# A change to a kernel

A Trainium2 kernel in Tile. Each change is traced through the code before it is run; then its result is given, and at the end why.

## The inputs

The reference program's inputs, by name, type and shape:

~~~text
x: float32 [8192, 32]
src: int32 [262144]
dst: int32 [262144]
edge_attr_32: float32 [262144, 32]
edge_attr_4: float32 [262144, 4]
edge_type_64: int32 [262144]
edge_weight: float32 [262144]
L0_gnn_weight: float32 [64, 32, 32]
L3_gnn_W1: float32 [32, 64]
L3_gnn_b1: float32 [64]
L3_gnn_W2: float32 [64, 256]
L3_gnn_b2: float32 [256]
L3_gnn_si_w0: float32 [8, 8]
L3_gnn_si_w1: float32 [8, 8]
~~~

## The kernel

This version passes the check below. Parts that the changes do not touch are left out, as marked.

~~~python
from contextlib import ExitStack
import numpy as np
import concourse.bacc as bacc
import concourse.bass as bass
import concourse.tile as tile
from concourse import mybir
from concourse._compat import with_exitstack
from concourse.bass_utils import run_bass_kernel_spmd
from concourse.masks import make_identity
FP = mybir.dt.float32
BF = mybir.dt.bfloat16
I32 = mybir.dt.int32
AF = mybir.ActivationFunctionType
OP = mybir.AluOpType
AX = mybir.AxisListType
PSUM = bass.MemoryType.PSUM
DRAM = bass.MemoryType.DRAM
P = 128
N = 8192
E = 262144
D = 32
R = 64
NB = N // P
EPS = 1e-5
ALPHA = 0.25
C110 = 1.0 / np.sqrt(3.0)
SI = 1.0 / np.sqrt(8.0)
TT = E // P
GT = 8
GG = TT // GT
WS = N // GG
WT = 32
LC = 8
NC = E // P
TG = 4
GE = TG * P
NPAD = NB * GE
NSLOT = E + NPAD
NG = NSLOT // GE
SG = 8
NSG = NG // SG
ST = SG * TG
NT = NSLOT // P
W = 40
BC = 16
CH = 64
CC = 512
NCC = P * D // CC
class Flow:
    def __init__(self, tc, engine, name):
        self.e, self.n, self.seen = engine, 0, {}
        self.sem = tc.alloc_semaphore(f"{name}_done")
    def after(self, *marks):
        for sem, n in filter(None, marks):
            if self.seen.get(id(sem), 0) < n:
                self.e.wait_ge(sem, n)
                self.seen[id(sem)] = n
        return self.e
    def mark(self, ins):
        ins.then_inc(self.sem, 1)
        self.n += 1
        self.seen_self = self.n
        return (self.sem, self.n)
class Landing:
    def __init__(self, tc, name):
        self.sem, self.n = tc.alloc_semaphore(name), 0
    def add(self, ins):
        ins.then_inc(self.sem, 16)
        self.n += 16
        return (self.sem, self.n)
    def mark(self):
        return (self.sem, self.n)
MS = 64
RG = 4
NU = N // 8
CB = 256
AW = 41200
@with_exitstack
def in_order(ctx: ExitStack, tc, x, a, w0, w1, b1, w2, si, keep):
    nc = tc.nc
    dram = ctx.enter_context(tc.tile_pool(name="fdram", bufs=1, space=DRAM))
    const = ctx.enter_context(tc.tile_pool(name="fconst", bufs=1))
    pool = ctx.enter_context(tc.tile_pool(name="fps", bufs=1, space=PSUM))
    m = {}
    m["ytab"] = dram.tile([N * R, D], FP, name="fytab")
    m["xtab"] = dram.tile([N, D], FP, name="fxtab")
    m["hist"] = dram.tile([GG + 4, 8, 16], FP, name="fhist")
    m["amat"] = dram.tile([P, NU * 512], FP, name="famat")
    m["cmat"] = dram.tile([P, NU * 512], BF, name="fcmat")
    def sb(name, shape, dt=FP):
        m[name] = const.tile(shape, dt, name="f_" + name)
    sb("x_b", [P, NB, D])
    for name, dt in (("src", I32), ("row", I32), ("rel", FP)):
        sb(name, [P, TT], dt)
    sb("ident", [P, P])
    sb("shift", [P, 10 * WS])
    sb("iota_s", [P, P])
    sb("iota_b", [P, 16], BF)
    sb("stack", [P, D])
    sb("upper", [P, P])
    sb("small", [P, 8])
    sb("lnf", [P, 3, LC * D])
    sb("lns", [P, 4, LC])
    sb("arena", [P, AW])
    m["bank"] = pool.tile([P, 8, 512], FP, name="bank")
    res = keep.tile([P, NB, D], FP, name="x_a")
    m["x_a"] = res
    bad = keep.tile([1, 1], I32, name="bad")
    with tc.tile_critical():
        raw_layers(tc, x, a, w0, w1, b1, w2, si, m, bad)
    return res, bad
def raw_layers(tc, x, a, w0, w1, b1, w2, si, m, bad):
    nc = tc.nc
    PE, V, A, G, S = (Flow(tc, e, n) for e, n in ((nc.tensor, "pe"), (nc.vector, "dve"), (nc.scalar, "act"),
                                                  (nc.gpsimd, "pool"), (nc.sync, "sp")))
    bank, arena = m["bank"], m["arena"]
    x_a, x_b, src, row, rel = (m[k] for k in ("x_a", "x_b", "src", "row", "rel"))
    ident, shift, stack, small = (m[k] for k in ("ident", "shift", "stack", "small"))
    iota_s = m["iota_s"]
    ytab, xtab, hist, amat, cmat = (m[k] for k in ("ytab", "xtab", "hist", "amat", "cmat"))
    class Carve:
        def __init__(self, at=0):
            self.at = at
        def __call__(self, *shape, dt=FP, parts=P):
            n = int(np.prod(shape))
            words = n if dt != BF else n // 2
            v = arena[:parts, self.at:self.at + words]
            if dt != FP:
                v = v.bitcast(dt)
            self.at += words
            assert self.at <= AW, self.at
            if len(shape) == 2:
                v = v.rearrange("p (a b) -> p a b", b=shape[1])
            elif len(shape) == 3:
                v = v.rearrange("p (a b c) -> p a b c", b=shape[1], c=shape[2])
            elif len(shape) == 4:
                v = v.rearrange("p (a b c d) -> p a b c d", b=shape[1], c=shape[2], d=shape[3])
            return v
    def load(q, sem, dest, source):
        return Landing(tc, sem).add(q.e.dma_start(dest, source))
    def now(f):
        return (f.sem, f.n)
    def own(f, ins):
        mk = f.mark(ins)
        f.after(mk)
        return mk
    cut = Carve()
    meta_l = cut(P, 32, dt=BF)
    meta_k = cut(P, 32, dt=BF)
    meta_w = cut(P, 32)
    oh_l = cut(2, 16, P)
    oh_k = cut(2, 16, 2, 64)
    st_a = cut(2, 4, 2, 256)
    st_c = cut(2, 4, 2, 256, dt=BF)
    xg = cut(4, WT, D)
    oh = cut(4, GT, P, dt=BF)
    xp = cut(4, GT, 3, D, dt=BF)
    xr = cut(2, GT * D)
    win = cut(GG, D)
    end0 = cut.at
    cut = Carve(8192)
    rg = cut(64, MS, 3)
    rgi = rg.rearrange("p a b c -> p (a b c)").bitcast(I32).rearrange("p (a b c) -> p a b c", b=MS, c=3)
    cut = Carve(8192)
    nxt = cut(TT, dt=I32)
    base = cut(GG, GT, dt=I32)
    cut = Carve()
    oh_lo = cut(16 * GT, 16, 16, dt=BF)
    oh_hi = [cut(8 * GT, 16, 8, dt=BF)]
    dg = cut
    dg4, pre, idx, idx2 = dg(4, 64), dg(2, 64), dg(64, dt=I32), dg(64, dt=I32)
    NY = 5
    ys = cut(NY, 4, 512)
    w0_s = cut(R * D)
    xT = cut(NB // 4, P)
    oh_hi.append(cut(8 * GT, 16, 8, dt=BF))
    mask = cut(16, 16)
    c16 = cut(16, 16)
    ev = cut(2, 16, 16)
    z = cut(64, parts=8)
    node = cut(64)
    digits = x_b.rearrange("p d f -> p (d f)")
    hi_b = digits[:, 0:TT // 2].bitcast(BF)
    lo_b = digits[:, TT // 2:TT].bitcast(BF)
    iota = bank[:, 7, 0:P]
    w_ps = bank[:, 7, P:2 * P]
    x_ps = bank[:, 7, 2 * P:2 * P + GT * D]
    dsti = rel.bitcast(I32)
    x_in = load(A, "ld_xt", xT.rearrange("p j n -> p (j n)"), a["xT"])
    w_ld = Landing(tc, "ld_w0")
    for q in range(4):
        w_in = w_ld.add(S.e.dma_start(w0_s[q * D:(q + 1) * D, :], w0))
# ... lines 193 to 210 left out
    own(G, G.e.affine_select(out=mask, in_=mask, compare_op=OP.is_ge, fill=0.0, base=0,
                             pattern=[[0, 16], [-8, 16]], channel_multiplier=1))
# ... lines 213 to 228 left out
    def beginnings():
        bf, xi = base.rearrange("p g t -> p (g t)"), x_a.rearrange("p d f -> p (d f)").bitcast(I32)
        V.after(dst_in, g2)
        own(V, V.e.tensor_tensor(bf, dsti, bf, op=OP.subtract))
        own(V, V.e.tensor_scalar(xi, bf, 15, None, op0=OP.bitwise_and))
        own(V, V.e.tensor_copy(lo_b.rearrange("p (n t g) -> p n t g", t=GT, g=16),
                               xi.rearrange("p (n g t) -> p n t g", t=GT, g=16)))
        own(V, V.e.tensor_scalar(xi, bf, 4, None, op0=OP.arith_shift_right))
# ... lines 237 to 239 left out
        own(V, V.e.tensor_tensor(nxt, dsti, nxt, op=OP.is_gt))
# ... lines 241 to 249 left out
        S.after(zm)
        h_ld = Landing(tc, "st_hist")
        for g in (0, GG + 2):
            h_ld.add(S.e.dma_start(hist[g:g + 2].rearrange("g h c -> (g h) c"), z[0:8, 0:32].rearrange("p (h c) -> p h c", c=16)))
# ... lines 254 to 293 left out
        pm = PE.mark(PE.e.matmul(bank[:, 6, 0:1], upper, pre[:, f, 63:64], start=True, stop=True))
# ... lines 295 to 322 left out
        pm = PE.mark(PE.e.matmul(bank[0:1, 6, 8:9], ok[:, 3:4], small[:, 1:2], start=True, stop=True))
        V.after(pm)
        own(V, V.e.tensor_copy(bad, bank[0:1, 6, 8:9]))
    def indirect(dest, table, ix):
        return G.e.indirect_dma_start(out=dest, out_offset=None, in_=table,
                                      in_offset=bass.IndirectOffsetOnAxis(ap=ix, axis=0))
# ... lines 329 to 334 left out
    for j in range(NB // 4):
        for c in range(4):
# ... lines 337 to 340 left out
            for h in range(2):
# ... lines 342 to 348 left out
                Q = A if busy or h == 0 else V
# ... lines 350 to 358 left out
    TP = 8
    g_ld = [[Landing(tc, f"gath{k}_{n}") for n in range(WT // TP)] for k in range(4)]
    LAG = 2
# ... lines 362 to 381 left out
    ln_last = [None]
    def normalize(l, c, acc, pm, x_in, x_out, x3=None):
        ds = slice(c * LC, (c + 1) * LC)
        y, yc, sq = (lnf[:, k].rearrange("p (d f) -> p d f", f=D) for k in range(3))
        V.after(pm, ln_last[0])
        read = own(V, V.e.tensor_add(y, acc.rearrange("p (d f) -> p d f", f=D), x_in[:, ds, :]))
        own(V, V.e.tensor_reduce(lns[:, 0], y, AX.X, OP.add))
        own(V, V.e.tensor_scalar(lns[:, 1], lns[:, 0], 1.0 / D, None, op0=OP.mult))
        vm = V.mark(V.e.tensor_sub(yc, y, lns[:, 1, :, None].to_broadcast([P, LC, D])))
        A.after(vm)
        V.after(A.mark(A.e.activation(sq, yc, AF.Square)))
        A.after(V.mark(V.e.tensor_reduce(lns[:, 2], sq, AX.X, OP.add)))
        V.after(A.mark(A.e.activation(lns[:, 0], lns[:, 2], AF.Sqrt, bias=eps, scale=1.0 / D)))
        own(V, V.e.reciprocal(lns[:, 3], lns[:, 0]))
        xo = x_out[:, ds, :]
        ln_last[0] = V.mark(V.e.tensor_tensor(xo, yc, lns[:, 3, :, None].to_broadcast([P, LC, D]), op=OP.mult))
        if x3 is not None:
            r1, r2 = y, sq
            V.after(ln_last[0])
            own(V, V.e.tensor_copy(x3[:, ds, 0:D], xo))
            own(V, V.e.tensor_sub(r1, xo, x3[:, ds, 0:D]))
            own(V, V.e.tensor_copy(x3[:, ds, D:2 * D], r1))
            own(V, V.e.tensor_sub(r2, r1, x3[:, ds, D:2 * D]))
            ln_last[0] = V.mark(V.e.tensor_copy(x3[:, ds, 2 * D:], r2))
        if l == 2:
            S.after(ln_last[0])
            x_st.add(S.e.dma_start(xtab.rearrange("(d p) f -> p d f", p=P)[:, ds, :], xo))
        return read
    def windows(c, acc, free):
        d0 = c * LC
        todo = []
# ... lines 413 to 428 left out
    def ready(c):
        return min(GG, 4 * (LC * (c + 1) - 1) + 5)
    def one_hot(o, t, n):
        return V.e.tensor_tensor(o, iota[:, None, :].to_broadcast([P, n, P]),
                                 rel[:, t:t + n, None].to_broadcast([P, n, P]), op=OP.is_equal)
# ... lines 434 to 440 left out
        V.e.tensor_scalar(holdi, srci, 7, None, op0=OP.arith_shift_right)
        own(V, V.e.tensor_tensor(key, key, node[:, :, None].to_broadcast([P, 64, MS]), op=OP.subtract))
        own(V, V.e.tensor_scalar(key, key, 0.0, 1000.0, op0=OP.not_equal, op1=OP.mult))
        own(V, V.e.tensor_scalar(srci, srci, 127, None, op0=OP.bitwise_and))
# ... lines 445 to 448 left out
        free = [None] * 4
# ... lines 450 to 470 left out
    def matrices(i):
        b, pp, k0 = i % 2, i // 2, 16 * (i % 2)
        WB = 8
# ... lines 474 to 486 left out
        for q in range(4):
            bk = [2 + (2 * units[0] + h) % 5 for h in range(2)]
            PE.after(*(bank_free[b5] for b5 in bk))
            for j in range(4):
                for h in range(2):
                    hs_ = slice(64 * h, 64 * h + 64)
                    ins = PE.e.matmul(bank[:, bk[h], :].rearrange("p (c s j) -> p c s j", s=64, j=4)[:, :, :, j],
                                      oh_l[hs_, b, 4 * q + j, :], oh_k[hs_, b, 4 * q + j], start=True, stop=True)
            pm = PE.mark(ins)
            A.after(pm, st_ld[b].mark() if q == 0 and st_ld[b].n else None)
            for h in range(2):
                A.e.activation(st_c[:, b, q, h], bank[:, bk[h], 0:256], AF.Copy)
                bank_free[bk[h]] = am = A.mark(A.e.activation(st_a[:, b, q, h], bank[:, bk[h], 256:512], AF.Copy))
            units[0] += 1
        oh_used[b] = pm
        S.after(am)
        st_ld[b].add(S.e.dma_start(amat[:, 2048 * i:2048 * (i + 1)], st_a[:, b].rearrange("p u h c -> p (u h c)")))
        st_ld[b].add(S.e.dma_start(cmat[:, 2048 * i:2048 * (i + 1)], st_c[:, b].rearrange("p u h c -> p (u h c)")))
    NS = TT // WT
    NO = 4
# ... lines 507 to 511 left out
    FIRST = 8
# ... lines 513 to 515 left out
    AHEAD = 12
# ... lines 517 to 520 left out
    def fetch_rows(g, h, let):
        if g < GG:
            G.after(let)
            gathers(ytab, row, g * GT // WT, g * GT % WT + h * GT // 2, GT // 2)
            if h == 1:
                landed[g] = under_way[-1]
    def parts(g):
        k, t0, u = g * GT // WT % 4, g * GT % WT, g % 4
        xv = xg[:, k, t0:t0 + GT, :].rearrange("p t f -> p (t f)")
        r = xr[:, g % 2]
        pi = x_ps.bitcast(I32)
        part = [xp[:, u, :, c, :] for c in range(3)]
        tf = lambda v: v.rearrange("p (t f) -> p t f", f=D)
        V.after(landed[g], prev_parts[0])
        own(V, V.e.tensor_scalar(pi, xv.bitcast(I32), upper16, None, op0=OP.bitwise_and))
        V.e.tensor_copy(part[0], tf(x_ps))
        taken[k][g % 4] = own(V, V.e.tensor_tensor(r, xv, x_ps, op=OP.subtract))
        own(V, V.e.tensor_scalar(pi, r.bitcast(I32), upper16, None, op0=OP.bitwise_and))
        V.e.tensor_copy(part[1], tf(x_ps))
        prev_parts[0] = V.mark(V.e.tensor_tensor(part[2], tf(r), tf(x_ps), op=OP.subtract))
        return prev_parts[0]
    def bank_out(n):
        V.after(sums_of[per * n + per - 1])
        agg_free[n % 2] = vm = V.mark(V.e.tensor_reduce(
            win[:, per * n:per * (n + 1), :], bank[:, n % 2, 0:per * 3 * D].rearrange("p (g c f) -> p g f c", c=3, f=D),
            AX.X, OP.add))
        return vm
    prev_parts = [None]
    for g in range(AHEAD):
        for h in range(2):
            fetch_rows(g, h, None)
    for g in range(GG + 2):
        if g >= 2 and (g - 2) % per == per - 1:
            vm = bank_out((g - 2) // per)
            while done < NB // LC and ready(done) <= g - 1:
                acc = bank[:, (g - 2) // per % 2, 0:LC * D]
                agg_free[(g - 2) // per % 2] = vm = normalize(0, done, acc, windows(done, acc, (vm,)), x_a, x_b)
                done += 1
        if g >= GG:
# ... lines 560 to 573 left out
        if g >= FIRST:
            upto = min(CB, (g - FIRST + 1) * CB // (GG - FIRST - 4))
            while made < upto:
                matrices(made)
                made += 1
                last_made = (now(PE), now(V))
        fetch_rows(g + AHEAD, 1, now(PE))
    stored = [ld.mark() for ld in st_ld]
    cut = Carve()
    buf = [cut(16384), cut(16384)]
    x3 = cut(NB, 3 * D, dt=BF)
    sums = cut(2, 512)
    TOP = cut.at
    si_s, sis = cut(P), cut(P)
    z = cut(NB, D)
    zx = cut(2, P)
    end = (now(PE), now(V), now(A), *stored)
    V.after(now(PE), now(A))
    A.after(now(PE), now(V))
    buf_free = [None, None]
    m_ld = [Landing(tc, f"ld_m{k}") for k in range(2)]
    seq = [(1, c) for c in range(32)] + [(2, c) for c in range(16)]
    land = {}
    def bring(n):
        if n < len(seq):
            l, c = seq[n]
            b = n % 2
            S.after(*(last_made if n == 0 else end if n == 1 else (buf_free[b],)))
            if l == 1:
                land[n] = m_ld[b].add(S.e.dma_start(buf[b], amat[:, c * 16384:(c + 1) * 16384]))
            else:
                land[n] = m_ld[b].add(S.e.dma_start(buf[b].bitcast(BF), cmat[:, c * 32768:(c + 1) * 32768]))
    bring(0)
    bring(1)
    PE.after(ln_last[0])
    sum_bank = [None, None]
    sum_free = [None, None]
    out_free = [None, None]
    pend = None
    outs = [0]
    zm = V.mark(V.e.memset(si_s, 0.0))
    S.after(zm)
    si_ld = Landing(tc, "ld_si")
    for q in range(4):
        si_in = si_ld.add(S.e.dma_start(si_s[q * D:(q + 1) * D, q * D:(q + 1) * D], si))
    zf = [None, None]
    own_part = [None]
    def self_part(j):
        xv = x_b[:, 4 * j:4 * j + 4, :].rearrange("p d f -> p (d f)")
        u = j % 2
        if j == 0:
            V.after(si_in)
            own_part[0] = V.mark(V.e.tensor_scalar(sis, si_s, float(SI), None, op0=OP.mult))
        PE.after(ln_last[0], zf[u], own_part[0])
        tm = PE.mark(PE.e.transpose(bank[:, 4 + u, 0:P], xv, ident))
        A.after(tm)
        PE.after(A.mark(A.e.activation(zx[:, u], bank[:, 4 + u, 0:P], AF.Copy)), zf[1 - u])
        V.after(PE.mark(PE.e.matmul(bank[:, 6, 0:P], zx[:, u], sis, start=True, stop=True)))
        zf[u] = V.mark(V.e.tensor_add(z[:, 4 * j:4 * j + 4, :].rearrange("p d f -> p (d f)"), bank[:, 6, 0:P], xv))
    def turn(l, c, n, am):
        nb = 2 if l == 1 else 4
        kk = 128 if l == 1 else 96
        o = outs[0] % 2
        d0 = c * nb % LC
        PE.after(am, out_free[o] if d0 == 0 else None)
        for d in range(nb):
            ins = PE.e.matmul(bank[:, 2 + o, (d0 + d) * D:(d0 + d + 1) * D], sums[0:kk, n % 2, d * P:(d + 1) * P],
                              stack[0:kk, :], start=True, stop=True)
        sum_free[n % 2] = pm = PE.mark(ins)
        if d0 + nb == LC:
            out_free[o] = normalize(l, c * nb // LC, bank[:, 2 + o, 0:LC * D], pm, x_b if l == 1 else x_a,
                                    x_a if l == 1 else x_b, x3 if l == 1 else None)
            outs[0] += 1
    for n, (l, c) in enumerate(seq):
        b = n % 2
        nn = 256 if l == 1 else 512
        if n == 32:
            turn(*pend)
            pend = None
            PE.after(ln_last[0])
        PE.after(land[n], sum_bank[b])
        mv = (buf[b] if l == 1 else buf[b].bitcast(BF)).rearrange("p (u h s j) -> p s u h j", h=2, s=64, j=4)
        for s in range(64):
            if l == 1:
                q = s % 4
                ins = PE.e.matmul(bank[q * D:(q + 1) * D, b, 0:256].rearrange("p (u h j) -> p u h j", h=2, j=4),
                                  x_b[:, s, :], mv[:, s], start=(s < 4), stop=(s >= 60), tile_position=(0, q * D))
            else:
                ins = PE.e.matmul(bank[0:96, b, 0:512].rearrange("p (u h j) -> p u h j", h=2, j=4),
                                  x3[:, s, :], mv[:, s], start=(s == 0), stop=(s == 63))
        buf_free[b] = pm = PE.mark(ins)
        bring(n + 2)
        kk = 128 if l == 1 else 96
        A.after(pm, sum_free[b])
        sum_bank[b] = am = A.mark(A.e.activation(
            sums[0:kk, b, 0:nn].rearrange("p (u j h) -> p u h j", h=2, j=4),
            bank[0:kk, b, 0:nn].rearrange("p (u h j) -> p u h j", h=2, j=4), AF.Copy))
        if pend:
            turn(*pend)
        if l == 2 and c >= 3 and c % 2 == 1:
            self_part(c - 3)
            self_part(c - 2)
        pend = (l, c, n, am)
    turn(*pend)
    free = [now(PE), now(V), now(A)]
    self_part(NB // 4 - 2)
    self_part(NB // 4 - 1)
    cut = Carve()
    xg = cut(4, WT, D)
    win = cut(GG, D)
    taken[:] = [[None] * (WT // TP) for _ in range(4)]
    G.after(*free)
    w1_s = cut(64)
    b1_s = cut(1)
# ... lines 688 to 695 left out
    MW = 344
    NP, NO = 6, 6
# ... lines 698 to 703 left out
    assert cut.at <= TOP
    S.after(*free)
    V.after(*free)
    c_ld = Landing(tc, "ld_c")
    for q in range(4):
        c_ld.add(S.e.dma_start(w1_s[q * D:(q + 1) * D, :], w1))
    for h in range(2):
        c_ld.add(S.e.dma_start(b1_s[64 * h:64 * h + 64], b1))
    c_in = c_ld.add(S.e.dma_start(w2_s[0:65], w2))
    for k in range(4):
        hm = V.mark(V.e.memset(hs[64:65, k], 1.0))
    e_ld = [Landing(tc, f"ld_ef{k}") for k in range(3)]
    s_ld = [Landing(tc, f"ld_sh{k}") for k in range(3)]
    ef_free, sh_free = [None] * 3, [None] * 3
    NQ = TT // 4
    G.after(x_st.mark())
    batch = {}
    def fetch(s):
        k = s % 3
        S.after(ef_free[k], sh_free[k])
        e_in = e_ld[k].add(S.e.dma_start(ef[:, k], a["ea32"][:, 2 * s:2 * s + 2, :]))
        s_in = s_ld[k].add(S.e.dma_start(sh[:, k].rearrange("p t c -> p (t c)"),
                                         a["ea4"][:, 4 * s * WT:4 * (s + 1) * WT]))
        batch[s] = dict(e=e_in, s=s_in)
    AHEAD = 8
    rows = {}
    factor = {}
    def fetch_rows(q):
        if q < NQ:
            G.after(quad.get(q - AHEAD, {}).get("w"))
            rows[q // 2] = gathers(xtab, src, q // 8, q % 8 * 4, 4)
    def factors(r):
        k, landed = rows[r]
        s, ts = r // 4, slice(r % 4 * 8, r % 4 * 8 + 8)
        b = batch[s]
        b["xg"] = k
# ... lines 740 to 744 left out
        shv = sh[:, s % 3, ts]
        V.after(landed[-1], factor.get(r - 1))
        xv = xg[:, k, ts]
        v = xv[:, :, 8:].rearrange("p t (i m) -> p t i m", m=3)
        vmk = V.mark(V.e.tensor_tensor(vs, v, shv[:, :, None, 1:4].to_broadcast([P, 8, 8, 3]), op=OP.mult))
        V.e.tensor_tensor(a0[:, u, ts, 0:8], xv[:, :, 0:8], shv[:, :, 0:1].to_broadcast([P, 8, 8]), op=OP.mult)
        V.e.tensor_tensor(vm[:, u, ts].rearrange("p t m i -> p t i m"), v,
                          shv[:, :, None, 0:1].to_broadcast([P, 8, 8, 3]), op=OP.mult)
# ... lines 753 to 758 left out
    fetch(2)
    PE.after(*free)
    A.after(*free)
    A.after(c_in, hm)
    h_free = None
    w_free = [zf[0], zf[1]]
    agg_free = [None, None]
    quad = {}
# ... lines 767 to 769 left out
    def w_bank():
        k = nxt[0] % 2
        nxt[0] += 1
        return k, bank[:, 3 + 2 * k:5 + 2 * k, :].rearrange("p b (h c) -> p (b h) c", c=256)
    def hidden(q):
        s = q // 8
        k = s % 3
        PE.after(batch[s]["e"], quad.get(q - 1, {}).get("h", h_free))
        for h in range(2):
            r = q % 4 + h
            ins = PE.e.matmul(bank[64 * h:64 * h + 64, 2, :], w1_s[r * D:(r + 1) * D, :],
                              ef[r * D:(r + 1) * D, k, (q % 8) // 4, :], start=True, stop=True,
                              tile_position=(r * D, 64 * h))
        pm = PE.mark(ins)
        if q % 8 == 6:
            ef_free[k] = pm
        for h in range(2):
            A.after(pm, quad.get(q + h - 4, {}).get("w"))
# ... lines 788 to 820 left out
        ins = None
# ... lines 822 to 877 left out
def any_order(ctx: ExitStack, tc, x, src, dst, ea32, ea4, et, ew, w0, w1, b1, w2, si, out):
    nc = tc.nc
    V, A, G, T = nc.vector, nc.scalar, nc.gpsimd, nc.tensor
    dram = ctx.enter_context(tc.tile_pool(name="dram", bufs=1, space=DRAM))
    const = ctx.enter_context(tc.tile_pool(name="const", bufs=1))
    recs = dram.tile([NSLOT, W], FP, name="recs")
    ytab = dram.tile([N * R, D], FP, name="ytab")
    xtabs = [dram.tile([N, D], FP, name=f"xtab{i}") for i in range(3)]
    parts = [dram.tile([NG, P, D], FP, name=f"parts{i}") for i in range(4)]
    ident = const.tile([P, P], FP, name="ident")
    make_identity(nc, ident)
    iota_n = const.tile([P, P], FP, name="iota_n")
    G.iota(iota_n, pattern=[[1, P]], base=0, channel_multiplier=0, allow_small_or_imprecise_dtypes=True)
    iota_p = const.tile([P, 1], FP, name="iota_p")
    G.iota(iota_p, pattern=[[0, 1]], base=0, channel_multiplier=1, allow_small_or_imprecise_dtypes=True)
    eps = const.tile([P, 1], FP, name="eps")
    V.memset(eps, EPS)
    ones_f = const.tile([P, P], FP, name="ones_f")
    V.memset(ones_f, 1.0)
    gsel = const.tile([P, 5, NB], FP, name="gsel")
    with ExitStack() as ph:
        big = ph.enter_context(tc.tile_pool(name="big", bufs=1))
        wk = ph.enter_context(tc.tile_pool(name="wk", bufs=2))
        rp = ph.enter_context(tc.tile_pool(name="rp", bufs=3))
        ps = ph.enter_context(tc.tile_pool(name="ps", bufs=1, space=PSUM))
        dst_i = big.tile([P, NC], I32, name="dst_i")
        nc.sync.dma_start(dst_i, dst.rearrange("(p c) -> p c", p=P))
        src_i = big.tile([P, NC], I32, name="src_i")
        A.dma_start(src_i, src.rearrange("(p c) -> p c", p=P))
        et_i = big.tile([P, NC], I32, name="et_i")
        A.dma_start(et_i, et.rearrange("(p c) -> p c", p=P))
        ew_s = big.tile([P, NC], FP, name="ew_s")
        nc.sync.dma_start(ew_s, ew.rearrange("(p c) -> p c", p=P))
        bk_i = big.tile([P, NC], I32, name="bk_i")
        V.tensor_scalar(bk_i, dst_i, 7, None, op0=OP.arith_shift_right)
        bk = big.tile([P, NC], BF, name="bk")
        V.tensor_copy(bk, bk_i)
        lo_i = big.tile([P, NC], I32, name="lo_i")
        V.tensor_scalar(lo_i, dst_i, 127, None, op0=OP.bitwise_and)
        cnt = big.tile([P, NB], FP, name="cnt")
        for b in range(NB):
            eq = wk.tile([P, NC], BF, name="eq")
            V.tensor_scalar(eq, bk, float(b), None, op0=OP.is_equal, op1=OP.add, accum_out=cnt[:, b:b + 1])
        upper = big.tile([P, P], FP, name="upper")
        V.tensor_scalar(upper, iota_n, iota_p, None, op0=OP.is_gt)
        upper_b = big.tile([P, P], BF, name="upper_b")
        V.tensor_copy(upper_b, upper)
        ones_b = big.tile([P, P], BF, name="ones_b")
        V.memset(ones_b, 1.0)
        def groups_of(shape, n, name):
            i = big.tile(shape, I32, name=name + "_i")
            V.tensor_scalar(i, n, float(GE - 1), None, op0=OP.add)
            j = big.tile(shape, I32, name=name + "_j")
            V.tensor_scalar(j, i, GE.bit_length() - 1, None, op0=OP.arith_shift_right)
            f = big.tile(shape, FP, name=name)
            V.tensor_copy(f, j)
            return f
        nb_ps = ps.tile([NB, P], FP, name="pa")
        T.matmul(nb_ps, cnt, ones_f, start=True, stop=True)
        pg = groups_of([NB, P], nb_ps, "pg")
        gs_ps = ps.tile([P, NB], FP, name="pa")
        T.matmul(gs_ps, pg, upper[:NB, :NB], start=True, stop=True)
        gstart = big.tile([P, NB], FP, name="gstart")
        V.tensor_copy(gstart, gs_ps)
        ge_ps = ps.tile([P, NB], FP, name="pa")
        T.matmul(ge_ps, pg, ident[:NB, :NB], start=True, stop=True)
        gend = big.tile([P, NB], FP, name="gend")
        V.tensor_add(gend, gstart, ge_ps)
        gid = big.tile([P, 5], FP, name="gid")
        G.iota(gid, pattern=[[P, 5]], base=0, channel_multiplier=1, allow_small_or_imprecise_dtypes=True)
        for c in range(5):
            lt = big.tile([P, NB], FP, name="lt")
            V.tensor_scalar(lt, gend, gid[:, c:c + 1], None, op0=OP.is_gt)
            V.scalar_tensor_tensor(gsel[:, c, :], gstart, gid[:, c:c + 1], lt, op0=OP.is_le, op1=OP.mult)
        nn_ps = ps.tile([P, 1], FP, name="pa")
        cnt2 = big.tile([P, NB, 2], FP, name="cnt2")
        V.tensor_copy(cnt2, cnt[:, :, None].to_broadcast([P, NB, 2]))
        T.matmul(nn_ps, cnt2.rearrange("p b h -> p (b h)"), ones_f[:, :1], start=True, stop=True)
        pn = big.tile([P, 2], FP, name="pn")
# ... lines 957 to 959 left out
        half = big.tile([P, NB, 2], FP, name="half")
        G.iota(half, pattern=[[2, NB], [0, 2]], base=0, channel_multiplier=0, allow_small_or_imprecise_dtypes=True)
        par_i = big.tile([P, 1], I32, name="par_i")
        G.iota(par_i, pattern=[[0, 1]], base=0, channel_multiplier=1)
        par_j = big.tile([P, 1], I32, name="par_j")
        V.tensor_scalar(par_j, par_i, 1, None, op0=OP.bitwise_and)
        par = big.tile([P, 1], FP, name="par")
        V.tensor_copy(par, par_j)
        even = big.tile([P, 1], FP, name="even")
        V.tensor_scalar(even, par, -1.0, 1.0, op0=OP.mult, op1=OP.add)
        m2 = big.tile([P, P], FP, name="m2")
        V.tensor_scalar(m2, half.rearrange("p b h -> p (b h)"), iota_p, even, op0=OP.is_gt, op1=OP.mult)
        pre_ps = ps.tile([P, 2], FP, name="pa")
        T.matmul(pre_ps, m2, pn, start=True, stop=True)
        pre = big.tile([P, 2], FP, name="pre")
        V.tensor_copy(pre, pre_ps)
        tot_ps = ps.tile([P, 1], FP, name="pa")
        T.matmul(tot_ps, even.to_broadcast([P, P]), pn[:, 0:1], start=True, stop=True)
        sc = big.tile([P, 8], FP, name="sc")
# ... lines 979 to 981 left out
        bix = big.tile([P, 1], FP, name="bix")
# ... lines 983 to 985 left out
        V.tensor_scalar(s_(4), s_(3), float(GE), s_(2), op0=OP.mult, op1=OP.add)
# ... lines 987 to 989 left out
        jv = big.tile([P, half_ge], FP, name="jv")
        G.iota(jv, pattern=[[1, half_ge]], base=0, channel_multiplier=0, allow_small_or_imprecise_dtypes=True)
        V.tensor_scalar(s_(7), par, float(half_ge), None, op0=OP.mult)
        jw = big.tile([P, half_ge], FP, name="jw")
        V.tensor_scalar(jw, jv, s_(7), None, op0=OP.add)
        used = big.tile([P, half_ge], FP, name="used")
        V.tensor_scalar(used, jw, s_(1), s_(6), op0=OP.is_lt, op1=OP.mult)
        ppos = big.tile([P, half_ge], I32, name="ppos")
        V.scalar_tensor_tensor(ppos, jw, s_(5), used, op0=OP.add, op1=OP.add)
        prec = big.tile([P, W], FP, name="prec")
        V.memset(prec, 0.0)
        V.memset(prec[:, 2:3], float(P))
        def scatter(pos, rec):
            st = G.indirect_dma_start(
                out=recs[:, :], out_offset=bass.IndirectOffsetOnAxis(ap=pos, axis=0), in_=rec, in_offset=None)
            tc.declare_no_dep(st.ins, group="recs", reason="each edge has a row of its own")
            tc.add_to_no_dep_group("recs", st.ins)
        iota_b = big.tile([P, NB, BC], BF, name="iota_b")
        G.iota(iota_b, pattern=[[1, NB], [0, BC]], base=0, channel_multiplier=0, allow_small_or_imprecise_dtypes=True)
        before = big.tile([P, BC, BC], BF, name="before")
        V.tensor_tensor(before, iota_n[:, :BC, None].to_broadcast([P, BC, BC]),
                        iota_n[:, None, :BC].to_broadcast([P, BC, BC]), op=OP.is_gt)
        w0_s = big.tile([D, R * D], FP, name="w0_s")
        nc.sync.dma_start(w0_s, w0)
        x_t = big.tile([P, NB, D], FP, name="x_t")
        A.dma_start(x_t, x.rearrange("(j p) d -> p j d", p=P))
        def table(j):
            tp = ps.tile([D, P], FP, name="pt")
            T.transpose(tp, x_t[:, j, :], ident)
            xT = wk.tile([D, P], FP, name="xT")
            A.activation(xT, tp, AF.Copy)
            yp = ps.tile([P, R * D], FP, name="py")
            for k in range(4):
                T.matmul(yp[:, k * 512:(k + 1) * 512], xT, w0_s[:, k * 512:(k + 1) * 512], start=True, stop=True)
            ys = wk.tile([P, R * D], FP, name="ys")
            A.activation(ys, yp, AF.Copy)
            nc.sync.dma_start(ytab[j * P * R:(j + 1) * P * R, :].rearrange("(p r) d -> p (r d)", p=P), ys)
        run = wk.tile([P, NB], FP, name="run")
        V.tensor_scalar(run, gstart, float(GE), None, op0=OP.mult)
        ea32_v = ea32.rearrange("(p c) d -> p c d", p=P)
        ea4_v = ea4.rearrange("(p c) d -> p c d", p=P)
        for ch in range(NC // CH):
            cs = slice(ch * CH, (ch + 1) * CH)
            e32 = rp.tile([P, CH, D], FP, name="e32", bufs=2)
            nc.sync.dma_start(e32, ea32_v[:, cs, :])
            e4 = rp.tile([P, CH, 4], FP, name="e4", bufs=2)
            A.dma_start(e4, ea4_v[:, cs, :])
            rec = rp.tile([P, CH, W], FP, name="rec")
# ... lines 1038 to 1045 left out
            pw = wk.tile([P, nk, BC, BC], BF, name="pw")
# ... lines 1047 to 1051 left out
            pos = wk.tile([P, nk, BC], FP, name="pos")
            V.tensor_reduce(pos, pw, AX.X, OP.add)
            sel = wk.tile([P, nk, BC], FP, name="sel")
            for k in range(nk):
                oh = wk.tile([P, NB, BC], BF, name="oh")
                V.tensor_tensor(oh, iota_b, bkc[:, k, None, :].to_broadcast([P, NB, BC]), op=OP.is_equal)
                s = wk.tile([P, NB], BF, name="s")
                with nc.allow_low_precision(reason="whole numbers up to 16"):
                    V.tensor_reduce(s, oh, AX.X, OP.add)
                pp = ps.tile([P, 2, NB], FP, name="pp", bufs=2)
                T.matmul(pp[:, 0], upper_b, s, start=True, stop=True)
                T.matmul(pp[:, 1], ones_b, s, start=True, stop=True)
                base = wk.tile([P, NB], FP, name="base")
                V.tensor_add(base, run, pp[:, 0])
                nrun = wk.tile([P, NB], FP, name="run")
                V.tensor_add(nrun, run, pp[:, 1])
                run = nrun
                pr = wk.tile([P, NB, BC], FP, name="pr")
                V.tensor_tensor(pr, oh, base[:, :, None].to_broadcast([P, NB, BC]), op=OP.mult)
                V.tensor_reduce(sel[:, k], pr.rearrange("p b c -> p c b"), AX.X, OP.add)
            posi = wk.tile([P, CH], I32, name="posi", bufs=3)
# ... lines 1073 to 1079 left out
    keep = ctx.enter_context(tc.tile_pool(name="keep", bufs=1))
    meta = keep.tile([P, NT, 4], FP, name="meta")
    xa = keep.tile([NB, P * D], FP, name="xa")
    xb = keep.tile([NB, P * D], FP, name="xb")
    nc.sync.dma_start(xa, x.rearrange("(b n) d -> b (n d)", b=NB))
    recs_v = recs.rearrange("(g p t) w -> p g (t w)", p=P, t=TG)
    def gather(dest, table, idx):
        G.indirect_dma_start(out=dest, out_offset=None, in_=table,
                             in_offset=bass.IndirectOffsetOnAxis(ap=idx, axis=0))
    def layer(l, table, x_in, x_out):
        with ExitStack() as ph:
            sb = ph.enter_context(tc.tile_pool(name=f"sb{l}", bufs=2))
            pst = ph.enter_context(tc.tile_pool(name=f"ps{l}", bufs=1, space=PSUM))
            if l == 3:
                w1_s = sb.tile([P, TG, 64], FP, name="w1_s", bufs=1)
# ... lines 1095 to 1097 left out
                b1_s = sb.tile([64, 1], FP, name="b1_s", bufs=1)
                nc.sync.dma_start(b1_s, b1)
                w2_s = sb.tile([65, 256], FP, name="w2_s", bufs=1)
                nc.sync.dma_start(w2_s, w2)
                hts = []
                for k in range(3):
                    h = sb.tile([65, TG, P], FP, name=f"h{k}", bufs=1)
                    V.memset(h[64:65], 1.0)
                    hts.append(h)
            for g in range(NSG):
                ts = slice(g * ST, (g + 1) * ST)
                gs = slice(g * SG, (g + 1) * SG)
                if l in (0, 3):
                    rc = sb.tile([P, ST, W], FP, name="rc", bufs=3)
# ... lines 1112 to 1114 left out
                idx = sb.tile([P, ST], I32, name="idx", bufs=3)
                V.tensor_copy(idx, meta[:, ts, 1 if l == 0 else 0])
                xg = sb.tile([P, ST, D], FP, name="xg", bufs=3)
                for t in range(ST):
                    gather(xg[:, t, :], table[:, :], idx[:, t:t + 1])
                if l == 1:
                    msg = sb.tile([P, ST, D], FP, name="msg")
# ... lines 1122 to 1126 left out
                agg = pst.tile([P, SG, D], FP, name="agg", bufs=2)
                for q in range(SG):
                    oh = sb.tile([P, TG, P], FP, name="oh", bufs=4)
# ... lines 1130 to 1134 left out
                ag = sb.tile([P, SG, D], FP, name="ag")
                A.activation(ag, agg, AF.Copy)
                A.dma_start(parts[l][gs].rearrange("g n d -> n g d"), ag)
        with ExitStack() as ph:
            sb = ph.enter_context(tc.tile_pool(name=f"ln{l}", bufs=2))
            pst = ph.enter_context(tc.tile_pool(name=f"lnps{l}", bufs=2, space=PSUM))
            pv = parts[l].rearrange("g n d -> g (n d)")
            if l == 3:
                si_s = sb.tile([P, P], FP, name="si_s", bufs=1)
# ... lines 1144 to 1146 left out
                sis = sb.tile([P, P], FP, name="sis", bufs=1)
                V.tensor_scalar(sis, si_s, float(SI), None, op0=OP.mult)
            for c in range(NCC):
                cs = slice(c * CC, (c + 1) * CC)
                nn = CC // D
                pt = sb.tile([P, 5, CC], FP, name="pt")
                nc.sync.dma_start(pt[:, 0:4, :], pv[0:4 * P, cs].rearrange("(a p) f -> p a f", p=P))
                A.dma_start(pt[0:NG - 4 * P, 4, :], pv[4 * P:, cs])
                acc = pst.tile([NB, CC], FP, name="acc")
# ... lines 1156 to 1158 left out
                y = sb.tile([NB, nn, D], FP, name="y")
                yf = y.rearrange("b n d -> b (n d)")
                V.tensor_add(yf, acc, x_in[:, cs])
                if l == 3:
                    xt_p = pst.tile([P, 4, NB], FP, name="xt_p")
                    for q in range(4):
                        T.transpose(xt_p[:, q, :], x_in[:, c * CC + q * P:c * CC + (q + 1) * P], ident[:NB, :NB])
                    xt = sb.tile([P, 4, NB], FP, name="xt")
                    A.activation(xt, xt_p, AF.Copy)
                    sip = pst.tile([NB, CC], FP, name="sip")
# ... lines 1169 to 1171 left out
                st = sb.tile([NB, 4, nn], FP, name="st")
                V.tensor_reduce(st[:, 0], y, AX.X, OP.add)
                V.tensor_scalar(st[:, 1], st[:, 0], 1.0 / D, None, op0=OP.mult)
                yc = sb.tile([NB, nn, D], FP, name="yc")
                V.tensor_sub(yc, y, st[:, 1, :, None].to_broadcast([NB, nn, D]))
                sq = sb.tile([NB, nn, D], FP, name="sq")
                A.activation(sq, yc, AF.Square)
                V.tensor_reduce(st[:, 2], sq, AX.X, OP.add)
                sd = sb.tile([NB, nn], FP, name="sd")
# ... lines 1181 to 1186 left out
    def edge_products(sb, pst, g, rc, xg, w1_s, b1_s, w2_s, hts):
        sh = sb.tile([P, ST, 4], FP, name="sh")
        V.tensor_scalar(sh, rc[:, :, 4:8], ALPHA, None, op0=OP.mult)
        shc = sb.tile([P, ST, 3], FP, name="shc")
        V.tensor_scalar(shc, rc[:, :, 5:8], float(ALPHA * C110), None, op0=OP.mult)
        v = xg[:, :, 8:].rearrange("p t (i m) -> p t i m", m=3)
        a0 = sb.tile([P, ST, 16], FP, name="a0")
        V.tensor_tensor(a0[:, :, 0:8], xg[:, :, 0:8], sh[:, :, 0:1].to_broadcast([P, ST, 8]), op=OP.mult)
        vs = sb.tile([P, ST, 8, 3], FP, name="vs")
        V.tensor_tensor(vs, v, shc[:, :, None, :].to_broadcast([P, ST, 8, 3]), op=OP.mult)
        V.tensor_reduce(a0[:, :, 8:16], vs, AX.X, OP.add)
        vm = sb.tile([P, ST, 3, 8], FP, name="vm")
        V.tensor_tensor(vm.rearrange("p t m i -> p t (m i)").rearrange("p t (m i) -> p t i m", i=8), v,
                        sh[:, :, None, 0:1].to_broadcast([P, ST, 8, 3]), op=OP.mult)
        msg = sb.tile([P, ST, D], FP, name="msg")
        red = sb.tile([P, ST, 4, 8], FP, name="red")
        ea = sb.tile([P, ST * D], FP, name="ea")
        A.activation(ea.rearrange("p (t f) -> p t f", f=D), rc[:, :, 8:], AF.Copy)
        for q in range(SG):
            qs = slice(q * TG, (q + 1) * TG)
            ef_p = pst.tile([P, P], FP, name="ef_p")
            T.transpose(ef_p, ea[:, q * P:(q + 1) * P], ident)
            ef = sb.tile([P, P], FP, name="ef")
            A.activation(ef, ef_p, AF.Copy)
            h_p = pst.tile([64, TG, P], FP, name="h_p")
# ... lines 1212 to 1215 left out
            w_p = pst.tile([P, TG, 256], FP, name="w_p", bufs=2)
            for t in range(TG):
                T.matmul(w_p[:, t, :], h[:, t, :], w2_s, start=True, stop=True)
            p0 = sb.tile([P, TG, 8, 16], FP, name="p0")
# ... lines 1220 to 1222 left out
            p1 = sb.tile([P, TG, 4, 64], FP, name="p1")
# ... lines 1224 to 1231 left out
        tm = sb.tile([P, ST, 8, 3], FP, name="tm")
# ... lines 1233 to 1242 left out
def gnn_kernel(ctx: ExitStack, tc, x, src, dst, ea32, ea4, et, ew, w0, w1, b1, w2, si, laid, out):
    nc = tc.nc
    keep = ctx.enter_context(tc.tile_pool(name="result", bufs=1))
    res, bad = in_order(tc, x, laid, w0, w1, b1, w2, si, keep)
    n_bad = nc.values_load(bad[0:1, 0:1], min_val=0, max_val=P)
    with tc.If(n_bad == 0) as fits:
        nc.sync.dma_start(out.rearrange("(d p) f -> p d f", p=P), res)
    with fits.Else():
        any_order(tc, x, src, dst, ea32, ea4, et, ew, w0, w1, b1, w2, si, out)
def kernel(**inputs):
# ... lines 1253 to 1272 left out
    rec = np.concatenate([rec, np.tile(np.array([0, N, 0], np.int32), (MS, 1))]).view(np.float32).reshape(-1, RG * 3)
# ... lines 1274 to 1279 left out
    args = [nc.dram_tensor(k, v.shape, mybir.dt.from_np(v.dtype), kind="ExternalInput").ap()
            for k, v in arrays.items()]
    more = {k[5:]: nc.dram_tensor(k, v.shape, mybir.dt.from_np(v.dtype), kind="ExternalInput").ap()
            for k, v in laid.items()}
    out = nc.dram_tensor("out_x", (N, D), FP, kind="ExternalOutput").ap()
# ... lines 1285 to 1289 left out
~~~

## The check

Each version is built for the chip and then run in the instruction-level simulator with its race detector on. The run must end, and the outputs must be finite and agree with the reference within bounds. A version can fail by a data race, a semaphore race, a deadlock, NaN or inf, wrong values, a read of memory that it has not written, or a refusal by the build. The simulator fills memory that was never written with NaN and refuses most reads of bytes that still belong to an earlier tile. Tile gives a tile its slot at its first write; tiles of one tag take their slots in the order in which the code first writes them, while other ready work may be reordered; a deadlock over slots is found when the kernel is built. The race detector takes semaphore waits and drains, with what follows from them, as order. Queue order serves between TensorE's matmuls and transposes, except in the row-tile case below; on another engine it does not order a compute instruction's write after an earlier compute instruction's read, whatever the distance. It also counts as data races, when nothing orders them, two engines on one PSUM bank and 32-partition quadrant, reads included; two matmuls from different row tiles of one tiling mode into one bank and quadrant; and two Pool instructions in which different Q7 cores both read or both write the same 16 partitions, the cores being counted from each operand's start partition. A wait on an engine's compute instruction covers its earlier compute instructions. Most reads of SBUF or PSUM bytes last written under another tensor's name are refused, padding included.

## Change 1, to the kernel above

~~~diff
--- before.py
+++ after.py
@@ -75,6 +75,7 @@
 NU = N // 8
 CB = 256
 AW = 41200
+U8 = mybir.dt.uint8
 @with_exitstack
 def in_order(ctx: ExitStack, tc, x, a, w0, w1, b1, w2, si, keep):
     nc = tc.nc
@@ -86,7 +87,7 @@
     m["xtab"] = dram.tile([N, D], FP, name="fxtab")
     m["hist"] = dram.tile([GG + 4, 8, 16], FP, name="fhist")
     m["amat"] = dram.tile([P, NU * 512], FP, name="famat")
-    m["cmat"] = dram.tile([P, NU * 512], BF, name="fcmat")
+    m["cmat"] = dram.tile([P, NU * 512], U8, name="fcmat")
     def sb(name, shape, dt=FP):
         m[name] = const.tile(shape, dt, name="f_" + name)
     sb("x_b", [P, NB, D])
@@ -123,7 +124,7 @@
             self.at = at
         def __call__(self, *shape, dt=FP, parts=P):
             n = int(np.prod(shape))
-            words = n if dt != BF else n // 2
+            words = n // {BF: 2, U8: 4}.get(dt, 1)
             v = arena[:parts, self.at:self.at + words]
             if dt != FP:
                 v = v.bitcast(dt)
@@ -151,7 +152,8 @@
     oh_l = cut(2, 16, P)
     oh_k = cut(2, 16, 2, 64)
     st_a = cut(2, 4, 2, 256)
-    st_c = cut(2, 4, 2, 256, dt=BF)
+    st_c = cut(2, 4, 2, 256, dt=U8)
+    cut(1024)
     xg = cut(4, WT, D)
     oh = cut(4, GT, P, dt=BF)
     xp = cut(4, GT, 3, D, dt=BF)
@@ -591,18 +593,22 @@
     V.after(now(PE), now(A))
     A.after(now(PE), now(V))
     buf_free = [None, None]
+    cast = {}
     m_ld = [Landing(tc, f"ld_m{k}") for k in range(2)]
     seq = [(1, c) for c in range(32)] + [(2, c) for c in range(16)]
     land = {}
+    u8 = [buf[0][:, 8192 * k:8192 * (k + 1)].bitcast(U8) for k in range(2)]
+    ring = [buf[1][:, 4096 * k:4096 * (k + 1)].bitcast(BF) for k in range(4)]
     def bring(n):
         if n < len(seq):
             l, c = seq[n]
             b = n % 2
-            S.after(*(last_made if n == 0 else end if n == 1 else (buf_free[b],)))
             if l == 1:
+                S.after(*(last_made if n == 0 else end if n == 1 else (buf_free[b],)))
                 land[n] = m_ld[b].add(S.e.dma_start(buf[b], amat[:, c * 16384:(c + 1) * 16384]))
             else:
-                land[n] = m_ld[b].add(S.e.dma_start(buf[b].bitcast(BF), cmat[:, c * 32768:(c + 1) * 32768]))
+                S.after(buf_free[0], *(cast.get(c - 2, [None])[-1] or ()))
+                land[n] = m_ld[b].add(S.e.dma_start(u8[c % 2], cmat[:, c * 32768:(c + 1) * 32768]))
     bring(0)
     bring(1)
     PE.after(ln_last[0])
@@ -618,6 +624,7 @@
         si_in = si_ld.add(S.e.dma_start(si_s[q * D:(q + 1) * D, q * D:(q + 1) * D], si))
     zf = [None, None]
     own_part = [None]
+    zx_in = {}
     def self_part(j):
         xv = x_b[:, 4 * j:4 * j + 4, :].rearrange("p d f -> p (d f)")
         u = j % 2
@@ -627,7 +634,11 @@
         PE.after(ln_last[0], zf[u], own_part[0])
         tm = PE.mark(PE.e.transpose(bank[:, 4 + u, 0:P], xv, ident))
         A.after(tm)
-        PE.after(A.mark(A.e.activation(zx[:, u], bank[:, 4 + u, 0:P], AF.Copy)), zf[1 - u])
+        zx_in[j] = A.mark(A.e.activation(zx[:, u], bank[:, 4 + u, 0:P], AF.Copy))
+    def self_rest(j):
+        xv = x_b[:, 4 * j:4 * j + 4, :].rearrange("p d f -> p (d f)")
+        u = j % 2
+        PE.after(zx_in[j], zf[1 - u])
         V.after(PE.mark(PE.e.matmul(bank[:, 6, 0:P], zx[:, u], sis, start=True, stop=True)))
         zf[u] = V.mark(V.e.tensor_add(z[:, 4 * j:4 * j + 4, :].rearrange("p d f -> p (d f)"), bank[:, 6, 0:P], xv))
     def turn(l, c, n, am):
@@ -644,40 +655,86 @@
             out_free[o] = normalize(l, c * nb // LC, bank[:, 2 + o, 0:LC * D], pm, x_b if l == 1 else x_a,
                                     x_a if l == 1 else x_b, x3 if l == 1 else None)
             outs[0] += 1
-    for n, (l, c) in enumerate(seq):
+    ring_free = [None] * 4
+    SHARE = (0, 48, 104, 128)
+    def widen(c):
+        if c >= 16:
+            return
+        cast[c] = []
+        v = u8[c % 2].rearrange("p (u r) -> p u r", r=256)
+        for k in range(4):
+            o = ring[k].rearrange("p (u r) -> p u r", r=64)
+            ms = []
+            for e, F in enumerate((V, A, G)):
+                us = slice(SHARE[e], SHARE[e + 1])
+                F.after(land[32 + c], ring_free[k])
+                src_, dst_ = v[:, us, 64 * k:64 * (k + 1)], o[:, us, :]
+                ms.append(F.mark(F.e.activation(dst_, src_, AF.Copy) if F is A else F.e.tensor_copy(dst_, src_)))
+            cast[c].append(ms)
+    for n in range(32):
+        l, c = seq[n]
         b = n % 2
-        nn = 256 if l == 1 else 512
-        if n == 32:
-            turn(*pend)
-            pend = None
-            PE.after(ln_last[0])
         PE.after(land[n], sum_bank[b])
-        mv = (buf[b] if l == 1 else buf[b].bitcast(BF)).rearrange("p (u h s j) -> p s u h j", h=2, s=64, j=4)
+        mv = buf[b].rearrange("p (u h s j) -> p s u h j", h=2, s=64, j=4)
         for s in range(64):
-            if l == 1:
-                q = s % 4
-                ins = PE.e.matmul(bank[q * D:(q + 1) * D, b, 0:256].rearrange("p (u h j) -> p u h j", h=2, j=4),
-                                  x_b[:, s, :], mv[:, s], start=(s < 4), stop=(s >= 60), tile_position=(0, q * D))
-            else:
-                ins = PE.e.matmul(bank[0:96, b, 0:512].rearrange("p (u h j) -> p u h j", h=2, j=4),
-                                  x3[:, s, :], mv[:, s], start=(s == 0), stop=(s == 63))
+            q = s % 4
+            ins = PE.e.matmul(bank[q * D:(q + 1) * D, b, 0:256].rearrange("p (u h j) -> p u h j", h=2, j=4),
+                              x_b[:, s, :], mv[:, s], start=(s < 4), stop=(s >= 60), tile_position=(0, q * D))
         buf_free[b] = pm = PE.mark(ins)
         bring(n + 2)
-        kk = 128 if l == 1 else 96
         A.after(pm, sum_free[b])
         sum_bank[b] = am = A.mark(A.e.activation(
-            sums[0:kk, b, 0:nn].rearrange("p (u j h) -> p u h j", h=2, j=4),
-            bank[0:kk, b, 0:nn].rearrange("p (u h j) -> p u h j", h=2, j=4), AF.Copy))
+            sums[:, b, 0:256].rearrange("p (u j h) -> p u h j", h=2, j=4),
+            bank[:, b, 0:256].rearrange("p (u h j) -> p u h j", h=2, j=4), AF.Copy))
         if pend:
             turn(*pend)
-        if l == 2 and c >= 3 and c % 2 == 1:
-            self_part(c - 3)
-            self_part(c - 2)
         pend = (l, c, n, am)
     turn(*pend)
-    free = [now(PE), now(V), now(A)]
-    self_part(NB // 4 - 2)
-    self_part(NB // 4 - 1)
+    for k in range(4):
+        ring_free[k] = buf_free[1]
+    widen(0)
+    PE.after(ln_last[0])
+    lag = []
+    self_todo, self_open = [], None
+    for c in range(16):
+        n = 32 + c
+        b = n % 2
+        if len(lag) > 1:
+            c0 = lag[0][1]
+            turn(*lag.pop(0))
+            if c0 % 2 == 1:
+                self_todo += [c0 - 1, c0]
+        if self_open is not None:
+            self_rest(self_open)
+            self_open = None
+        if self_todo and self_todo[0] < c - 3:
+            self_open = self_todo.pop(0)
+            self_part(self_open)
+        PE.after(sum_bank[b])
+        for k in range(4):
+            PE.after(*cast[c][k])
+            mv = ring[k].rearrange("p (u s j) -> p s u j", s=16, j=4)
+            for s in range(16):
+                ins = PE.e.matmul(bank[0:96, b, 0:512].rearrange("p (u j) -> p u j", j=4), x3[:, 16 * k + s, :], mv[:, s],
+                                  start=(k == 0 and s == 0), stop=(k == 3 and s == 15))
+            ring_free[k] = pm = PE.mark(ins)
+        bring(n + 2)
+        widen(c + 1)
+        A.after(pm, sum_free[b])
+        sum_bank[b] = am = A.mark(A.e.activation(
+            sums[0:96, b, 0:512].rearrange("p (u j h) -> p u h j", h=2, j=4),
+            bank[0:96, b, 0:512].rearrange("p (u h j) -> p u h j", h=2, j=4), AF.Copy))
+        lag.append((2, c, n, am))
+    for x in lag:
+        turn(*x)
+        if x[1] % 2 == 1:
+            self_todo += [x[1] - 1, x[1]]
+    free = [now(PE), now(V), now(A), now(G)]
+    if self_open is not None:
+        self_rest(self_open)
+    for j in self_todo:
+        self_part(j)
+        self_rest(j)
     cut = Carve()
     xg = cut(4, WT, D)
     win = cut(GG, D)
~~~

### Trace

1. Hunks in order.
- `U8` is defined; `cmat` in DRAM becomes uint8, `[P, NU*512]`.
- `Carve` gives U8 a quarter word per element; `st_c` becomes U8, followed by `cut(1024)`.
- New: `cast`, `u8[0..1]` over `buf[0]`, `ring[0..3]` over `buf[1]`; `bring` for l == 2 loads into `u8[c % 2]` on `m_ld[b]`.
- `self_part` is split into `self_part` and `self_rest` (banks 4, 5, 6, `zx`, `zf`, `zx_in`).
- `widen(c)` casts u8 to bf16 on V, A and G; the loop is split by layer; `turn` is lagged through `lag`; `free` gains `now(G)`.

2. Arena layout. `st_c` held 2·4·2·256 = 4096 elements in 2048 words; now 1024 words plus 1024 of padding, so `xg` and later offsets stay. `u8[k]` is 8192 words = 32768 bytes, matching the `cmat` slice of 32768. `ring[k]` is 4096 words = 8192 bf16 = 128 × 64. Sixteen chunks of 32768 give 524288 = NU·512. The sizes agree.

3. Operands. The `st_c` to `cmat` and `cmat` to `u8` DMAs are U8 on both sides, so the SP queue does no cast. `A.e.activation(st_c[...], bank[...], AF.Copy)` reads PSUM and writes uint8 to SBUF. G's `tensor_copy` touches SBUF only, all 128 partitions from partition 0. Whether ScalarE and GpSimd convert uint8 here the Trainium skill does not say. The values in `cmat` come from `oh_l` and `oh_k`, built in lines of `matrices` that are left out; small whole counts would fit uint8.

4. Index mapping. A chunk is (u 64, h 2, s 64, j 4). `v` views it as (uh 128, r 256), with r = 4s + j. Slice `64*k:64*(k+1)` is s in 16k..16k+15. `ring[k]` is (uh, s 16, j 4), `mv[:, s]` is [P, 128, 4], paired with `x3[:, 16*k + s, :]`. The output `(u j)` with 128 × 4 columns equals the old `(u h j)`. `SHARE` covers 0..48, 48..104, 104..128 without gap. `start` falls on k = 0, s = 0 only. The product is the old one.

5. Loads into `u8`. `bring(32)` is issued at n = 30 after `buf_free[0] = pm`, the last reader of `buf[0]`; `cast.get(-2, [None])[-1] or ()` is empty. `bring(33)` at n = 31 writes the upper half of `buf[0]` under the same wait. `bring(34)` is called at c = 0 and waits `cast[0][-1]`, the k = 3 marks of V, A and G, which cover their earlier reads of `u8[0]`. At the last loads, `bring(47)` at c = 13 waits `cast[13][-1]`, built by `widen(13)` at c = 12. On `m_ld[b]`, DMA n + 2 is issued only after all three casters have waited `land[n]`, so one DMA is in flight per semaphore. Closed by that `S.after`.

6. `ring`. `widen(0)` waits `ring_free[k] = buf_free[1]`, the n = 31 matmuls that last read `buf[1]`. Later `widen(c+1)` waits the k-th group of chunk c, and PE waits `cast[c][k]` from all three engines. G's successive copies: for `widen(0)`, k = 0..3 follow each other with no wait between. They all start at partition 0, so each Q7 core keeps its own 16 partitions and no two cores share. Write after write of `ring[k]` follows from PE's wait chain.

7. `sums` with the lagged `turn`. Run of `lag`: c = 0: empty, A copies n = 32 into `sums[0]`, waiting `sum_free[0]` from `turn` of n = 30. c = 1: length 1, no turn, A copies n = 33 into `sums[1]`, waiting `turn` of n = 31. c = 2: length 2, `turn` of n = 32 runs first and sets `sum_free[0]`; A's copy of n = 34 then waits it. c = 15: `turn` of n = 45, then the copy of n = 47. After the loop n = 46 and 47 are turned. No slot is overwritten before it is read. `PE.after(sum_bank[b])` still guards banks 0 and 1.

8. `turn` and `normalize`. `d0 = c*4 % 8`, `outs[0]` advances on odd c, order unchanged. The last layer-1 `turn` precedes `PE.after(ln_last[0])`, which covers all `x3` writes. `widen(0)` marks V afterwards but leaves `ln_last[0]` alone; V issues `normalize` first, and it waits only on work already issued. No cycle.

9. When `self_part(j)` reads `x_b`. Chunk c0 odd normalizes blocks 4(c0−1)..4(c0+1)−1, so j = c0−1 and c0 are ready. `turn` of c0 = 1 is at c = 3; `0 < c - 3` first holds at c = 4. `self_part(0)` at c = 4, `self_rest(0)` and `self_part(1)` at c = 5, up to `self_part(11)` at c = 15 (11 < 12), whose block was turned at c = 13. The tail runs `self_rest(11)`, then j = 12, 13 (added at c = 15) and 14, 15. All 16 are covered. PE waits `ln_last[0]` before the transpose, and V's read of `xv` comes after its wait on a later PE mark.

10. Banks 4, 5, 6. Does the transpose of j into bank 4+u collide with A's copy for j−2? `zf[u]` is V's add for j−2, after the matmul that waited `zx_in[j-2]`: ordered. A's write of `zx[:, u]` waits `tm`, which completes after matmul j−2; the Trainium skill, "PSUM — Partial Sum Buffer", states that matmuls complete in program order. Bank 6: matmul j waits `zf[1-u]`, set by `self_rest(j-1)`, which always precedes it. Closed.

11. `zx`, `z`, `sis` lie above `TOP`; earlier arena users below `end0` and `AW` were covered by `end` waits on V and A, unchanged. G now writes `buf[1]` and reads `buf[0]`: its waits on `land[32]` and `buf_free[1]` follow from `bring(1)`'s wait on `end`.

12. Next phase. `xg`, `win` and weights reuse `buf`. `free` is taken after the last turns and includes `now(G)`, so S, V, A and PE wait for G's final casts; G waits on its own mark, already incremented by issued work. `G.after(x_st.mark())` still follows all eight `xtab` stores. `w_free = [zf[0], zf[1]]` holds j = 14 and 15, as before. G.after is called at build time in `widen`; G never waits on work that depends on a later G instruction.

13. Removed waits: `PE.after(land[n])` for layer 2 is replaced by the casters' wait; `buf_free[b]` for l == 2 by `cast` and `ring_free`; the n == 32 block is reproduced.

14. Weighing. No unordered access, cycle or index error shows in the printed lines. The riskiest new access is the DMA overwriting `u8[c % 2]` while three engines read it, closed by `S.after(buf_free[0], *(cast.get(c - 2, [None])[-1] or ()))`. What stays open is uint8 acceptance on ScalarE and GpSimd and the range of the `cmat` values. The forecast is a pass.

Verdict before the run: it passes the check (chance of passing: 77 in 100).

### Result

The version failed with a semaphore race.

~~~text
SemaphoreRace: PE (I-34744) waits for semaphore $140 ld_m1 >= 256, which can be met by SP (I-34664) (incremented it to 256) and also by SP (I-34808) (incremented it to 272): on hardware the wait may pass after either.
~~~

## Trying a fix

PE's wait for `ld_m1` >= 256 is `PE.after(land[n], sum_bank[b])` at n = 31: `m_ld[1]` serves odd n, and the sixteen loads 1 to 31 at 16 each make 256. The increment to 272 is load 33, from `bring(n + 2)` at n = 31. For it the new layer-2 line waits `buf_free[0]`, the n = 30 matmuls, and `cast.get(-1, ...)`, which is empty. Both come before PE's wait for load 31, so load 33 is ordered neither after that wait nor after load 31's increments. Writing `buf[0]` twice justified `buf_free[0]` for the bytes, but the semaphore still alternates with `b`. Step 5 overlooked this. A repair can make load 33 also wait for `buf_free[1]`, the n = 31 mark. Load 32 has its own mark; loads 34 onward wait for all three casters. A wait in `bring` keeps both semaphores.

~~~diff
--- before.py
+++ after.py
@@ -608,5 +608,5 @@
                 land[n] = m_ld[b].add(S.e.dma_start(buf[b], amat[:, c * 16384:(c + 1) * 16384]))
             else:
-                S.after(buf_free[0], *(cast.get(c - 2, [None])[-1] or ()))
+                S.after(*buf_free, *(cast.get(c - 2, [None])[-1] or ()))
                 land[n] = m_ld[b].add(S.e.dma_start(u8[c % 2], cmat[:, c * 32768:(c + 1) * 32768]))
     bring(0)
~~~

At n = 31 `buf_free[1]` already holds that turn's PE mark when `bring(33)` is called, so SP issues load 33 only after PE has passed its wait for 256. At n = 30 the added mark is that of n = 29, and later calls find both marks seen, so no cycle arises. No space or count changes. What remains is a fault hidden behind this one, in the uint8 casts or the lagged turns; the printed order there looks complete. Chance of passing: 85 in 100.

The patched version passed the check.

The pass confirms that the message goes once SP issues load 33 after the n = 31 matmuls; the patched version was not run on a chip. It cures the fault, and the uint8 casts stay. It gives up the overlap of load 33 with those matmuls. A second pair of semaphores for the `cmat` loads, one for each half of `u8`, made beside `m_ld`, would be another place to mend. A single one would not do: load 33 is not ordered after the casters' waits for load 32. "Both come before PE's wait" fits only `buf_free[0]`: the `cast` term is empty and orders nothing.

## Why change 1 failed

A wait for at least a count must not be open to an increment that it did not count, unless that increment is ordered after the wait or after the increments that it did count. The check's race detector applies this to each semaphore.

Before the change, load 33 waited on `buf_free[b]` with b = 1. PE signals that mark after its n = 31 matmuls, and so after its wait on `land[31]`.

A chip is exposed too (not run). The Trainium skill, "DMA: Bandwidth & Descriptors", states that with two DMAs in flight on one semaphore, the later one's early engine completions can fill the count. PE could then read stale parts of `buf[1]`.

The trace in hindsight. Step 5 went wrong. It claimed: "On `m_ld[b]`, DMA n + 2 is issued only after all three casters have waited `land[n]`, so one DMA is in flight per semaphore." That holds from `bring(34)` on. For `bring(33)` the previous DMA on `m_ld[1]` is load 31, whose waiter is PE, not a caster. The step checked the destination bytes and assumed that the semaphore was covered as well. Asking, for each semaphore, what orders the first layer-2 load after the wait on the last layer-1 load would have found the gap.

Step 13 is false for the same reason: `cast` and `ring_free` do not replace the removed `buf_free[b]` wait at n = 33. The patched version brings that wait back through `*buf_free`.

Step 14 is false where it says that no unordered access shows in the printed lines: PE's reads of `buf[1]` at n = 31 rest on the wait that load 33 can help to meet. The `S.after` that step 14 quotes frees the bytes of `u8`, but it does not hold `bring(33)` behind that wait.

To carry over. When a change alters the wait in front of a DMA but keeps its completion semaphore, check for each load, above all the first ones after a phase switch, that wherever a wait counts the previous load of that same semaphore but not this one, this one is issued only after that wait has passed, or after all increments that the wait counted have arrived. A wait that frees the destination bytes does not show this.
